# A change to a kernel

A Trainium2 kernel in raw Bass. Each change is traced through the code before it is run; then its result is given, and at the end why.

## The inputs

The reference program's inputs, by name, type and shape:

~~~text
L0_attn_x: float32 [2, 1024, 128]
L0_attn_Wq: float32 [128, 128]
L0_attn_bq: float32 [128]
L0_attn_Wk: float32 [128, 128]
L0_attn_bk: float32 [128]
L0_attn_Wv: float32 [128, 128]
L0_attn_bv: float32 [128]
L0_attn_Wp: float32 [128, 128]
L0_attn_bp: float32 [128]
L0_attn_rel_bias_table: float32 [32, 16]
L0_ffn_Wr: float32 [128, 8]
L0_ffn_norm_w: float32 [8, 128]
L0_ffn_Wg: float32 [8, 128, 256]
L0_ffn_Wu: float32 [8, 128, 256]
L0_ffn_Wd: float32 [8, 256, 128]
L0_ffn_f_norm: float32 [128]
L0_ffn_fWg: float32 [128, 64]
L0_ffn_fWu: float32 [128, 64]
L0_ffn_fWd: float32 [64, 128]
~~~

## The kernel

This version passes the check below. Parts that the changes do not touch are left out, as marked.

~~~python
from contextlib import ExitStack
import concourse.bass as bass
from concourse import mybir
F32 = mybir.dt.float32
BF16 = mybir.dt.bfloat16
U32 = mybir.dt.uint32
I32 = mybir.dt.int32
ALU = mybir.AluOpType
ACT = mybir.ActivationFunctionType
AX = mybir.AxisListType
P = 128
B, T, C = 2, 1024, 128
H, D = 16, 8
TPB = T // P
TT = B * TPB
HG = 4
NG = B * H // HG
CH = 4
NCH = TT // CH
CW = CH * P
NB = 32
NV = 3 * P
QK_ROWS = 9 * D
M_ROW = QK_ROWS
VW = 32
E_NUM, FF, F4, CAP = 8, 256, 64, 512
STACK_IN = 6 * 16
WARM_FIRST, WARM_STACK, WARM_SLOTS = 8, 8, 32
NBUF = 3
PBUF = 4
ROW = C + 4
SCALE = float(D) ** -0.5
LN_EPS, RMS_EPS = 1e-5, 1e-6
FAR = 1.0e6
BIG = 3.0e38
UNITS = [(0, 0), (0, 1), (0, 2), (0, 3), (1, 0), (1, 4), (1, 1), (1, 5), (1, 2), (1, 6), (1, 3), (1, 7)]
NU = len(UNITS)
SUNITS = [(0, (0, 1, 2, 3))] + [(t, hs) for t in (1, 2, 3) for hs in ((0, 1), (2, 3))] \
    + [(t, (g,)) for t in (4, 5, 6, 7) for g in range(HG)]
AV_LAG = 3
AV_AT = [0, 3, 1, 0, 4, 4, 3, 2, 3, 4, 3, 2]
Y_AT = (10, 4)
S_AT = [0, 0, 2, 3, 5, 7, 12, 13, 18, 21, 24, 25, 28, 30, 32, 34, 38, 40, 41, 44, 46, 48, 50]
M_AT = 58
def first_col(qb, kt):
    return max(0, kt - CH * qb) * P
def near(qb, kt):
    lo, hi = max(kt, CH * qb), min(kt + 2, CH * qb + CH)
    return (lo - CH * qb) * P, (hi - CH * qb) * P, (lo - kt) * P
NEAR = [n for n, u in enumerate(UNITS) if near(*u)[0] < near(*u)[1]]
NN = len(NEAR)
def s_offset(t, k):
    return k * (t + 1) * P if t < 2 else k * 512
SPANS = [(0, TPB), (TPB, TT)]
SPAN_ENDS = {end // CH - 1: i for i, (_, end) in enumerate(SPANS)}
SPAN_STARTS = {first: i for i, (first, _) in enumerate(SPANS)}
TOKENS_AT = {0: [("A", 0), ("A", 1)], 1: [("B", 0), ("B", 1)], 6: [("C", 0), ("C", 1)], 7: [("D", 0)],
             9: [("A", 2), ("X", 0), ("E", 0)], 10: [("NEAR", 10)], 11: [("NEAR", 11), ("B", 2)]}
LAST_NEAR = [10, 11]
N_FLIP = H * 2 * P // 512
TOKENS_LAST = [("A", 3), ("B", 3), ("F", 0), ("F", 1), ("C", 2), ("C", 3), ("D", 1), ("X", 1), ("E", 1),
# ... lines 62 to 78 left out
def plan(prev, do_s, do_t, last):
    out = []
    for n, item in enumerate(exp_plan(last) + [None]):
        if do_s:
            out += [("S", su) for su in range(len(SUNITS)) if S_AT[su] == n]
# ... lines 84 to 93 left out
    return out
def positive(v):
    return not isinstance(v, int) or v > 0
def layer_kernel(nc, x, Wq, bq, Wk, bk, Wv, bv, Wp, bp, table, Wr, norm_w, Wg, Wu, Wd, f_norm,
                 fWg, fWu, fWd, c_wide, c_onehot, c_mask, c_rows, c_ones, out):
    ctx = ExitStack()
    with ctx:
        def sb(name, shape, dt=F32):
            return ctx.enter_context(nc.sbuf_tensor(name, shape, dt))
        def sem(name):
            return ctx.enter_context(nc.semaphore(name))
        q_parts = nc.dram_tensor("q_parts", [NG, 3, D, HG * T], BF16, kind="Internal")
        k_parts = nc.dram_tensor("k_parts", [NG, 3, D, HG * T], BF16, kind="Internal")
        g_vec = nc.dram_tensor("g_vec", [H, NV], F32, kind="Internal")
        r_vec = nc.dram_tensor("r_vec", [H, NV], BF16, kind="Internal")
        slots = nc.dram_tensor("slots", [E_NUM * CAP, ROW], F32, kind="Internal")
        ps_slot = ctx.enter_context(nc.psum_tensor("ps_slot", [P, 2, 1024], F32))
        ps_st = ctx.enter_context(nc.psum_tensor("ps_st", [P, 3, 512], F32))
        ps_av = ctx.enter_context(nc.psum_tensor("ps_av", [P, 512], F32))
        wide = sb("wide", [P, 2 * T + 5 * P + E_NUM + TT])
        cos_t, sin_t = wide[:, 0:T], wide[:, T:2 * T]
        ident = wide[:, 2 * T:2 * T + P]
        below = wide[:, 2 * T + P:2 * T + 2 * P]
        swap = wide[:, 2 * T + 2 * P:2 * T + 4 * P]
        flip = wide[:, 2 * T + 4 * P:2 * T + 5 * P]
        expert_no = wide[:, 2 * T + 5 * P:2 * T + 5 * P + E_NUM]
# ... lines 120 to 136 left out
        newton = sb("newton", [P, 4, TT])
        q_stack = sb("q_stack", [P, NBUF, HG, T], BF16)
        k_stack = sb("k_stack", [P, NBUF, HG, T], BF16)
        v_all = sb("v_all", [P, NG, TPB * HG * D])
# ... lines 141 to 164 left out
        uT = wide[:, 0:TT * P]
        u_rows = f_all[:, 0:TT * ROW].rearrange("p (t c) -> p t c", c=ROW)
        small = f_all[:, TT * ROW:TT * ROW + 57 * TT]
        v_flat = v_all[:, :, :].rearrange("p a b -> p (a b)")
        yT = [v_flat[:, i * CW:(i + 1) * CW] for i in range(2)]
        f_act = [v_flat[:, (2 + i) * CW:(3 + i) * CW] for i in range(2)] + yT
        x1 = x_sb
        def stack_floats(st, buf, n):
            return st[:, buf, :, :].rearrange("p g t -> p (g t)").bitcast(F32).rearrange("p (e f) -> p e f", e=n)
        wg_all, wu_all = stack_floats(q_stack, 2, E_NUM), stack_floats(k_stack, 2, E_NUM)
        wd_all = stack_floats(k_stack, 0, 2 * E_NUM)
        def col(i, n=1):
            return small[:, i * TT:(i + n) * TT].rearrange("p (t k) -> p t k", k=n)
        wgu = [pro[:, i * 512:(i + 1) * 512] for i in range(2)]
        e0 = 1024
        slot_in = [pro[:, e0 + i * 4 * ROW:e0 + (i + 1) * 4 * ROW].rearrange("p (j c) -> p j c", c=ROW) for i in range(2)]
        e1 = e0 + 8 * ROW
        slotT = [pro[:, e1 + i * 512:e1 + (i + 1) * 512] for i in range(2)]
        e2 = e1 + 1024
        gated = [pro[:, e2 + i * 1024:e2 + (i + 1) * 1024].rearrange("p (c n) -> p c n", c=2) for i in range(2)]
        e3 = e2 + 2048
        e_out = [pro[:, e3 + i * 512:e3 + (i + 1) * 512].rearrange("p (j c) -> p j c", c=C) for i in range(2)]
        tmp_g = y_raw[:, :, :]
        fw = sb("fw", [P, 2 * F4 + C])
        router = sb("router", [P, E_NUM])
        e_norm = sb("e_norm", [P, E_NUM])
        e_wt = sb("e_wt", [P, 2, 3, 4])
        e_row_tok = sb("e_row_tok", [P, 2, 4])
        e_tok = sb("e_tok", [P, 2, 4], U32)
        fn_col = sb("fn_col", [P, 1])
        slot_no = sb("slot_no", [P, 2, TT], U32)
        mx8 = sb("mx8", [P, TT, 8])
        ix8 = sb("ix8", [P, TT, 8], U32)
        sel_b = sb("sel_b", [P, TT * E_NUM], BF16)
        x_in = [sem(f"x_in{i}") for i in range(NCH)]
        w_in = sem("w_in")
        c_in = sem("c_in")
# ... lines 202 to 258 left out
        fw_in = sem("fw_in")
        fw_done = sem("fw_done")
        fgu_ps = sem("fgu_ps")
        f_gelu = sem("f_gelu")
        f_act_done = sem("f_act_done")
        f_ps = sem("f_ps")
        base1 = sem("base1")
        base_done = sem("base_done")
        init_out = sem("init_out")
        trash_out = sem("trash_out")
        dispatched = sem("dispatched")
        base_out = sem("base_out")
        ew_in = sem("ew_in")
        es_in = [sem(f"es_in{i}") for i in range(2)]
        ew_done = sem("ew_done")
        eT_ps = sem("eT_ps")
        eT_sb = sem("eT_sb")
        gu_ps = sem("gu_ps")
        e_gelu = sem("e_gelu")
        e_gated = sem("e_gated")
        eo_ps = sem("eo_ps")
        ewt = sem("ewt")
        ewt_done = sem("ewt_done")
        eo_done = sem("eo_done")
        added = sem("added")
        tile_seen = sem("tile_seen")
        stack_free = sem("stack_free")
        add_turn = sem("add_turn")
        slots_free = sem("slots_free")
        x_tiles = x.rearrange("b (t p) c -> p (b t) c", p=P)
        out_tiles = out[0:B * T, :].rearrange("(t p) c -> p t c", p=P)
        block = ctx.enter_context(nc.Block())
        def step_args(i):
            return [(2 + 3 * i + j, (2 + j) % NBUF, i + (2 + j) // NBUF) for j in range(3)]
        def slot_base(s):
            if isinstance(s, int) and s < 2:
                return 24 * s
            return 26 * s - 3
        def base_parity(s):
            return slot_base(s) % 2 if isinstance(s, int) else 1
        def flip_bank(j):
            return ps_st[:, j % 4, :] if j % 4 < 3 else ps_av[:, :]
        def load_tiles(eng, dst, vec):
            src = bass.AP(tensor=vec, offset=0, ap=[[1, P], [NV, H], [1, 2 * P]])
            eng.dma_start(dst[:, :].rearrange("p (h c) -> p h c", h=H), src).then_inc(toep_in, 16)
        def load_group(eng, dst, src, n, buf, sems):
            w = HG * 2 * P
            eng.dma_start(dst[:, buf, :, :].rearrange("p g c -> p (g c)"),
                          src[:, bass.ds((n % (H // HG)) * w, w)]).then_inc(sems[buf], 16)
        @block.sync
        def _(sp):
            for c in range(NCH):
                sp.dma_start(x_sb[:, c * CH:(c + 1) * CH, :], x_tiles[:, c * CH:(c + 1) * CH, :]).then_inc(x_in[c], 16)
                if c == 1:
                    for i, w in enumerate((Wq, Wk, Wv, Wp)):
                        sp.dma_start(w_attn[:, i, :], w[:, :]).then_inc(w_in, 16)
            def store_parts(c):
                for i, dst in enumerate((q_parts, k_parts)):
                    sp.wait_ge(part_lo, 2 * c + i + 1)
                    for a in range(3):
                        n0, tok = (c // 2) * 4, (c % 2) * CW
                        ap = bass.AP(tensor=dst, offset=(n0 * 3 + a) * HG * D * T + tok,
                                     ap=[[3 * HG * D * T, 4], [T, HG * D], [1, CW]])
                        sp.dma_start(ap, part_f[i][c % 2][:, a, :]).then_inc(parts_out[i][c % 2], 16)
            sp.dma_start(bp_row[:, :], bass.AP(tensor=bp.tensor, offset=0, ap=[[0, P], [1, C]])).then_inc(late_in, 16)
            sp.dma_start(e_norm[:, :], norm_w.rearrange("e h -> h e"), allow_slow_non_contiguous=True).then_inc(late_in, 16)
            sp.dma_start(router[:, :], Wr[:, :]).then_inc(late_in, 16)
# ... lines 326 to 340 left out
            def load_stack(n, buf):
                for a in range(3):
                    sp.dma_start(q_stack[24 * a:24 * a + 24, buf, :, :].rearrange("p g t -> p (g t)"),
                                 bass.AP(tensor=q_parts, offset=n * (3 * HG * D * T) + a * (HG * D * T),
                                         ap=[[0, 3], [HG * T, D], [1, HG * T]])).then_inc(stack_in[buf], 16)
                sp.dma_start(k_stack[0:QK_ROWS, buf, :, :].rearrange("p g t -> p (g t)"),
                             bass.AP(tensor=k_parts, offset=n * (3 * HG * D * T),
                                     ap=[[0, 3], [HG * T, 3 * D], [1, HG * T]])).then_inc(stack_in[buf], 16)
                sp.dma_start(q_stack[M_ROW:M_ROW + 3, buf, :, :].rearrange("p g t -> p (g t)").bitcast(F32),
                             c_ones[3:6, 0:HG * T // 2]).then_inc(stack_in[buf], 16)
                load_group(sp, b_grp, b_all, n, buf, stack_in)
            for i in range(2):
                for j in range(2):
                    sp.wait_ge(parts_out[i][j], 1 * 48)
            sp.wait_ge(toep_in, 32)
            load_stack(0, 0)
            load_stack(1, 1)
            store_parts(2)
            store_parts(3)
            for e in range(E_NUM):
                sp.dma_start(slots[e * CAP:(e + 1) * CAP, :], c_rows[:, :]).then_inc(init_out, 16)
            sp.dma_start(out[B * T:B * T + CAP, :], c_rows[:, 0:C]).then_inc(trash_out, 16)
            for i in range(2):
                for j in range(2):
                    sp.wait_ge(parts_out[i][j], 2 * 48)
            def step(s, buf, fill, more=True):
                if more:
                    if positive(48 * (s - 1)):
                        sp.wait_ge(near_done, NN * (s - 1))
                        sp.sem_inc(stack_free, 1)
                    load_stack((s + 1) % NG, (buf + 1) % NBUF)
                    load_group(sp, f_grp, f_all, s + 1, (buf + 1) % NBUF, factors_in)
                sp.wait_ge(mrows_sb, s + 1)
                sp.dma_start(q_stack[M_ROW:M_ROW + 3, buf, :, :].rearrange("a g (t p) -> a (g t) p", p=P),
                             max_rows[:, :]).then_inc(mrows_in, 16)
            step(0, 0, 0, more=False)
            sp.wait_ge(flip_sb, N_FLIP)
            step(1, 1, 0)
            for s in range(2, NG):
                step(s, s % NBUF, s // NBUF, more=(s + 1 < NG))
            sp.wait_ge(near_done, NN * (NG - 1))
            for dst, src in ((wg_all, Wg), (wu_all, Wu)):
                sp.dma_start(dst, src.rearrange("e h f -> h e f")).then_inc(ew_in, 16)
            sp.dma_start(wd_all, Wd.rearrange("e (c p) h -> p (e c) h", p=P)).then_inc(ew_in, 16)
            def load_slots(e, i):
                src = slots[bass.ds(e * CAP, CAP), :].rearrange("(p j) c -> p j c", j=4)
                sp.dma_start(slot_in[i], src).then_inc(es_in[i], 16)
            sp.wait_ge(dispatched, 2 * TT * 16)
            load_slots(0, 0)
            load_slots(1, 1)
            sp.wait_ge(base_done, TT)
            sp.dma_start(out_tiles, x1[:, :, :]).then_inc(base_out, 16)
            def more_slots(e, i):
                sp.wait_ge(ewt_done, 2 * (e - 1))
                sp.sem_inc(slots_free, 1)
                load_slots(e, i)
            with sp.Fori(0, E_NUM // 2 - 1) as k:
                for i in range(2):
                    more_slots(2 * k + 2 + i, i)
        @block.gpsimd
        def _(pool):
            pool.memset(ones_b[:, :], 1.0).then_inc(const_b, 1)
            flat = [st[:, :, :, :].rearrange("p a b c -> p (a b c)").bitcast(F32) for st in (q_stack, k_stack)]
            pool.memset(flat[0], 0.0).then_inc(zeroed, 1)
            pool.wait_ge(w_in, 64)
            for i in range(2):
                src = w_attn[:, i, :].rearrange("p (n g d) -> p n d g", g=HG, d=D)
                plain = w_attn[:, 4 + i, :].rearrange("p (n d g) -> p n d g", g=HG, d=D)
                other = w_attn[:, 6 + i, :].rearrange("p (n d g) -> p n d g", g=HG, d=D)
# ... lines 410 to 416 left out
            pool.memset(v_grp[:, :, :, :, D:D + 1], 1.0).then_inc(fixed, 1)
            for c in range(NCH):
                for i in range(2):
                    pool.wait_ge(part_hi, 2 * c + i + 1)
                    if c >= 1:
                        pool.wait_ge(part_lo, 2 * (c - 1) + i + 1)
                    pool.tensor_tensor(qk_rest[i], qk_f[i], part_f[i][c % 2][:, 0, :], ALU.subtract).then_inc(rest_done, 1)
                for i in range(2):
                    pool.wait_ge(part_mid, 2 * c + i + 1)
                    pool.tensor_tensor(part_f[i][c % 2][:, 2, :], qk_rest[i], part_f[i][c % 2][:, 1, :],
                                       ALU.subtract).then_inc(part_lo, 1)
            pool.wait_ge(late_in, 64)
            pool.wait_ge(xn_done, TT)
            bp_all = bass.AP(tensor=bp_row, offset=0, ap=[[C, P], [0, TT], [1, C]])
            pool.tensor_tensor(x_sb[:, :, :], x_sb[:, :, :], bp_all, ALU.add).then_inc(xb_done, 1)
            def step(s, buf, fill, last=False):
                fbuf = (buf - 1) % NBUF
                pool.wait_ge(factors_in[fbuf], 16 * (fill + 1))
                for r, u in enumerate(NEAR):
                    if last and u in LAST_NEAR:
                        continue
                    qb, kt = UNITS[u]
                    lo, hi, fo = near(qb, kt)
                    pr = probs[:, u % PBUF, :, lo:hi]
                    pool.wait_ge(exp_done, 48 * (s - 1) + HG * (u + 1))
                    if fo == 0:
                        diag = probs[:, u % PBUF, :, lo:lo + P]
                        pool.sem_inc(tile_seen, 1)
                        pool.affine_select(out=diag, in_=diag, compare_op=ALU.is_ge, fill=0.0, base=0,
                                           pattern=[[0, HG], [1, P]], channel_multiplier=-1).then_inc(masked, 1)
                        pool.wait_ge(masked, TPB * (s - 1) + kt + 1)
                    pool.tensor_tensor(pr, pr, f_grp[:, fbuf, :, fo:fo + hi - lo], ALU.mult).then_inc(near_done, 1)
            step(1, 1, 0)
            with pool.Fori(0, 2) as i:
                for j, (s, buf, _) in enumerate(step_args(i)):
                    step(s, buf, i + (1 + j) // NBUF)
            step(NG, NG % NBUF, (NG - 1) // NBUF, last=True)
            pool.wait_ge(init_out, 16 * E_NUM)
            for t in range(TT):
                if t in SPAN_STARTS:
                    pool.wait_ge(rows_ready, SPAN_STARTS[t] + 1)
                for k in range(2):
                    pool.indirect_dma_start(slots[:, :], bass.IndirectOffsetOnAxis(ap=slot_no[:, k, t:t + 1], axis=0),
                                            u_rows[:, t, :], None, bounds_check=E_NUM * CAP - 1,
                                            oob_is_err=False).then_inc(dispatched, 16)
            pool.wait_ge(base_out, 16)
            pool.wait_ge(trash_out, 16)
            def add_rows(e, i):
                pool.wait_ge(eo_done, 5 * (e + 1))
                if positive(e):
                    pool.wait_ge(added, 64 * e)
                    pool.sem_inc(add_turn, 1)
                for j in range(4):
                    pool.indirect_dma_start(out[:, :], bass.IndirectOffsetOnAxis(ap=e_tok[:, i, j:j + 1], axis=0),
                                            e_out[i][:, j, :], None, bounds_check=B * T + CAP - 1,
                                            oob_is_err=True, compute_op=ALU.add).then_inc(added, 16)
            add_rows(0, 0)
            add_rows(1, 1)
            with pool.Fori(1, E_NUM // 2) as k:
                for i in range(2):
                    add_rows(2 * k + i, i)
            pool.wait_ge(added, 64 * E_NUM)
        @block.scalar
        def _(act):
            act.dma_start(wide[:, 2 * T:], c_wide[:, 2 * T:]).then_inc(c_in, 16)
            act.dma_start(bcol[:, 0:1], bq.rearrange("(p a) -> p a", a=1)).then_inc(c_in, 16)
            act.dma_start(bcol[:, 1:2], bk.rearrange("(p a) -> p a", a=1)).then_inc(c_in, 16)
            act.dma_start(onehot[:, :], c_onehot[:, :]).then_inc(t_in, 16)
            act.dma_start(tab[:, :], table[:, :]).then_inc(t_in, 16)
            act.dma_start(vmask[:, :, :], c_mask[:, :, :]).then_inc(t_in, 16)
            act.dma_start(wide[:, 0:2 * T], c_wide[:, 0:2 * T]).then_inc(rope_in, 16)
            act.dma_start(bv_row[:, :], bass.AP(tensor=bv.tensor, offset=0, ap=[[0, P], [1, C]])).then_inc(rope_in, 16)
            def copy_xnT(c):
                act.wait_ge(xnT_ps, c + 1)
                if c >= 2:
                    act.wait_ge(v_ps, c - 1)
                act.activation(xnT[c % 2], ps_av[:, :], ACT.Copy).then_inc(xnT_sb, 1)
            act.wait_ge(vec_ps, 2)
            act.activation(g_sb, ps_st[0:H, 1, 0:NV], ACT.Exp, scale=SCALE).then_inc(vec_exp, 1)
            copy_xnT(0)
            for c in range(NCH):
                for i in range(2):
                    act.wait_ge(rope_done, 2 * c + i + 1)
                    if c >= 2:
                        act.wait_ge(parts_out[i][c % 2], 48 * (c // 2))
                    act.activation(part_f[i][c % 2][:, 0, :], qk_f[i], ACT.Copy).then_inc(part_hi, 1)
                    if i == 0 and c + 1 < NCH:
                        copy_xnT(c + 1)
                for i in range(2):
                    act.wait_ge(rest_done, 2 * c + i + 1)
                    act.activation(part_f[i][c % 2][:, 1, :], qk_rest[i], ACT.Copy).then_inc(part_mid, 1)
            def copy_v(n, buf):
                act.activation(v_grp[:, buf, :, :, 0:D],
                               v_all[:, bass.ds(n, 1), :].rearrange("p a (t g d) -> p (a t) g d", g=HG, d=D),
                               ACT.Copy).then_inc(v_copied, 1)
            def token_exp(b):
                act.wait_ge(ex_ready, b + 1)
                part = col(16, 9)[:, SPANS[b][0]:SPANS[b][1], :]
                act.activation(part, part, ACT.Exp).then_inc(ex_done, 1)
            def step(s, buf, fill, prev=True, do_s=True, last=False):
                for what in plan(prev, do_s, True, last):
                    if what[0] == "X":
                        token_exp(what[1])
                    if what[0] == "M":
                        copy_v(s, buf)
                    if what[0] == "ST":
                        u, g = what[1:]
                        qb, kt = UNITS[u]
                        c0 = first_col(qb, kt)
                        if g == 0 and (u >= PBUF or positive(NU * (s - 1))):
                            act.wait_ge(av_done, NU * (s - 1) + u - PBUF + 1)
                        n = HG * u + g
                        act.wait_ge(scores, 48 * (s - 1) + n + 1)
                        act.activation(probs[:, u % PBUF, g, c0:512], ps_st[:, n % 3, c0:512], ACT.Exp,
                                       scale=SCALE).then_inc(exp_done, 1)
                    if what[0] == "EVAC":
                        qb, back = what[1:]
                        act.wait_ge(av_done, NU * (s + back) - (NU - 4 if qb == 0 else 0))
                        old = 2 * (s + back - 1) + (1 if qb else -1)
                        if positive(old):
                            act.wait_ge(y_rcp_done, old)
                        act.activation(y_raw[:, qb, :], ps_av[:, :], ACT.Copy).then_inc(y_evac, 1)
# ... lines 539 to 543 left out
            load_group(act, f_grp, f_all, 1, 1, factors_in)
            act.wait_ge(part_lo, 2 * NCH)
            for i in range(2):
                for j in range(2):
                    act.wait_ge(parts_out[i][j], 48 * NCH // 2)
            act.wait_ge(vec_out, 32)
            act.wait_ge(v_done, NCH)
            act.wait_ge(fixed, 1)
            copy_v(0, 0)
# ... lines 553 to 565 left out
            def turned(e, i):
                act.wait_ge(eT_ps, e + 1)
                if positive(e - 1):
                    act.wait_ge(gu_ps, 2 * (e - 1))
                act.activation(slotT[i], ps_slot[:, 0, i * 512:(i + 1) * 512], ACT.Copy).then_inc(eT_sb, 1)
            def gelu(e, c):
                act.wait_ge(gu_ps, 2 * e + c + 1)
                if positive(2 * e + c - 1):
                    act.wait_ge(e_gated, 2 * e + c - 1)
                act.activation(tmp_g[:, c, :], ps_st[:, c, :], ACT.Gelu).then_inc(e_gelu, 1)
            act.wait_ge(f_act_done, NCH)
            turned(0, 0)
            gelu(0, 0)
# ... lines 579 to 594 left out
        def _(pe):
            def keep_warm(n):
                some = wide[:, 2 * T:2 * T + 2 * P].bitcast(BF16)
                with pe.Fori(0, n):
                    pe.matmul(ps_av[:, :], ones_b[:, :], some, start=True, stop=True)
# ... lines 600 to 612 left out
            def turn_xn(c):
                pe.wait_ge(xn_done, CH * (c + 1))
                if c >= 1:
                    pe.wait_ge(xnT_sb, c)
                for t in range(CH):
                    mm = pe.transpose(ps_av[:, t * P:(t + 1) * P], xn[c % 2][:, t, :], ident)
                mm.then_inc(xnT_ps, 1)
# ... lines 620 to 679 left out
                            pe.wait_ge(slot_used, unit_at["C", tile // CH] + 1)
# ... lines 681 to 693 left out
            def step(s, buf, fill, prev=True, do_s=True, do_t=True, last=False):
# ... lines 695 to 762 left out
                return k + n_slot
            pe.wait_ge(rope_half, 4 * NCH)
            pe.wait_ge(v_done, NCH)
            pe.wait_ge(vec_done, 2)
            pe.wait_ge(toep_in, 32)
            pe.wait_ge(ones_in, 16)
            pe.wait_ge(xnT_sb, NCH)
            keep_warm(WARM_STACK)
            step(0, 0, 0, prev=False, do_t=False)
# ... lines 772 to 802 left out
            def turn(e, i, n):
                pe.wait_ge(es_in[i], 16 * (n + 1))
                if positive(e - 1):
                    pe.wait_ge(eT_sb, e - 1)
                for j in range(4):
                    mm = pe.transpose(ps_slot[:, 0, i * 512 + j * P:i * 512 + (j + 1) * P], slot_in[i][:, j, 0:C], ident)
                mm.then_inc(eT_ps, 1)
            def gate_up(e, i, c):
                pe.wait_ge(eT_sb, e + 1)
                pe.wait_ge(ew_done, 2 * (e + 1))
                if positive(2 * e + c - 1):
                    pe.wait_ge(e_gated, 2 * e + c - 1)
                pe.matmul(ps_st[:, c, :], wgu[i][:, c * P:(c + 1) * P], slotT[i], start=True, stop=True)
                up = ps_st[:, 2, :] if c == 0 else ps_av[:, :]
                pe.matmul(up, wgu[i][:, FF + c * P:FF + (c + 1) * P], slotT[i], start=True,
                          stop=True).then_inc(gu_ps, 1)
            def down(e, i):
                pe.wait_ge(e_gated, 2 * (e + 1))
                for j in range(4):
                    for c in range(2):
                        mm = pe.matmul(ps_slot[:, 1, i * 512 + j * C:i * 512 + (j + 1) * C],
                                       gated[i][:, c, j * P:(j + 1) * P],
                                       wd_all[:, bass.ds(2 * e + c, 1), :].rearrange("p a c -> p (a c)"),
                                       start=(c == 0), stop=(c == 1))
                mm.then_inc(eo_ps, 1)
            keep_warm(WARM_SLOTS)
            pe.wait_ge(base_done, TT // 2)
            turn(0, 0, 0)
            gate_up(0, 0, 0)
            turn(1, 1, 0)
            gate_up(0, 0, 1)
            pe.wait_ge(base_done, TT)
            with pe.Fori(0, E_NUM // 2 - 1) as k:
                gate_up(2 * k + 1, 1, 0)
# ... lines 837 to 848 left out
        def _(dve):
# ... lines 850 to 854 left out
            def after(ins):
                own[0] += 1
                ins.then_inc(in_order, 1)
                dve.wait_ge(in_order, own[0])
            def rsqrt(dst, v, t):
                after(dve.tensor_scalar(dst.bitcast(U32), v.bitcast(U32), 1, None, ALU.logical_shift_right))
                after(dve.tensor_scalar(dst.bitcast(I32), dst.bitcast(I32), -1.0, float(0x5F3759DF), ALU.mult, ALU.add))
                for _ in range(3):
                    after(dve.tensor_tensor(t, dst, dst, ALU.mult))
                    after(dve.scalar_tensor_tensor(out=t, in0=t, scalar=-0.5, in1=v, op0=ALU.mult, op1=ALU.mult))
                    after(dve.scalar_tensor_tensor(out=dst, in0=t, scalar=1.5, in1=dst, op0=ALU.add, op1=ALU.mult))
            stat_count = [0]
            def norm_stats(src, tiles):
                for t in tiles:
                    dve.bn_stats(stats[:, t, :], src[:, t, :]).then_inc(st_done, 1)
                stat_count[0] += len(tiles)
                dve.wait_ge(st_done, stat_count[0])
                for t in tiles:
                    dve.bn_aggr(mv[:, t, :], stats[:, t, :]).then_inc(mv_done, 1)
                dve.wait_ge(mv_done, stat_count[0])
            def first_norm(tiles):
                norm_stats(x_sb, tiles)
                r, n = slice(tiles[0], tiles[-1] + 1), len(tiles)
                after(dve.tensor_scalar(newton[:, 0, 0:n], mv[:, r, 1], LN_EPS, None, ALU.add))
                rsqrt(rstd[:, 0, r], newton[:, 0, 0:n], newton[:, 1, 0:n])
            def normalise(c):
                if c >= 2:
                    dve.wait_ge(xnT_ps, c - 1)
                for t in range(CH):
                    tile = c * CH + t
                    dve.tensor_scalar(xn[c % 2][:, t, :], x_sb[:, tile, :], mv[:, tile, 0:1], rstd[:, 0, tile:tile + 1],
                                      ALU.subtract, ALU.mult).then_inc(xn_done, 1)
            dve.wait_ge(x_in[0], 16)
            dve.wait_ge(x_in[1], 16)
# ... lines 889 to 893 left out
            dve.tensor_tensor(g_sb, g_sb, vmask[:, 0, :], ALU.mult).then_inc(vec_done, 1)
            dve.tensor_tensor(r_sb, ps_st[0:H, 2, 0:NV], vmask[:, 1, :], ALU.add).then_inc(vec_done, 1)
            dve.wait_ge(bswap_ps, 1)
            dve.tensor_copy(bcol_perm[:, :], ps_st[:, 0, 0:4]).then_inc(bswap_sb, 1)
# ... lines 898 to 902 left out
            for c in range(NCH):
                tok = (c % 2) * CW
                for i in range(2):
# ... lines 906 to 909 left out
                    dve.scalar_tensor_tensor(out=rope_a, in0=ps_slot[:, i, 0:512], scalar=bcol_perm[:, i:i + 1],
                                             in1=cos_t[:, tok:tok + CW], op0=ALU.add, op1=ALU.mult).then_inc(rope_half, 1)
                    dve.scalar_tensor_tensor(out=rope_b, in0=ps_slot[:, i, 512:1024], scalar=bcol_perm[:, 2 + i:3 + i],
                                             in1=sin_t[:, tok:tok + CW], op0=ALU.add, op1=ALU.mult).then_inc(rope_half, 1)
                    dve.wait_ge(rope_half, 2 * n + 2)
                    if c >= 1:
                        dve.wait_ge(rest_done, 2 * (c - 1) + i + 1)
                    dve.tensor_tensor(qk_f[i], rope_a, rope_b, ALU.add).then_inc(rope_done, 1)
                if c + 2 < NCH:
                    normalise(c + 2)
# ... lines 920 to 922 left out
                dve.tensor_tensor(dst, ps_st[:, 0, :].rearrange("p (t n c) -> p t n c", t=CH, n=4),
                                  bass.AP(tensor=bv_row, offset=0, ap=[[C, P], [0, CH], [HG * D, 4], [1, HG * D]]),
                                  ALU.add).then_inc(v_done, 1)
            def step(s, buf, fill, prev=True, do_s=True, do_t=True, last=False):
                k, slot = slot_base(s), base_parity(s)
                n_slot, n_max = 0, 0
                for what in plan(prev, do_s, do_t, last):
# ... lines 930 to 942 left out
                    elif what[0] == "S":
# ... lines 944 to 952 left out
                        if n_max == len(SUNITS):
# ... lines 954 to 956 left out
                            dve.wait_ge(msplit, 4 * s + 1)
                            dve.tensor_tensor(max_rest[:, :], flat, max_parts[:, 0, :], ALU.subtract).then_inc(msplit, 1)
                            dve.wait_ge(msplit, 4 * s + 2)
                            dve.tensor_copy(max_parts[:, 1, :], max_rest[:, :]).then_inc(msplit, 1)
                            dve.wait_ge(msplit, 4 * s + 3)
                            dve.tensor_tensor(max_parts[:, 2, :], max_rest[:, :], max_parts[:, 1, :],
                                              ALU.subtract).then_inc(msplit, 1)
                    elif what[0] == "M":
                        dve.wait_ge(slot_full, k + n_slot + 1)
# ... lines 966 to 986 left out
            def wide_col(a, n):
                return bass.AP(tensor=a.tensor, offset=a.offset, ap=[list(d) for d in a.ap[:-1]] + [[0, n]])
            RINV, W1, W2, S1, OVF, IDX1, IDX2, BASE1, BASE2, POS1, POS2, O1, O2, SUM = range(14)
            EXPS, ONE1, ONE2, LG = 16, 25, 33, 41
            def token_unit(what, k, slot):
# ... lines 992 to 996 left out
                elif kind == "B":
                    x_c = x_sb[:, c * CH:(c + 1) * CH, :]
                    dve.wait_ge(xb_done, 1)
                    dve.tensor_tensor(x_c, src.rearrange("p (t c) -> p t c", t=CH), x_c, ALU.add).then_inc(slot_used, 1)
                    dve.wait_ge(slot_used, k + 1)
                    norm_stats(x_sb, range(c * CH, (c + 1) * CH))
# ... lines 1003 to 1014 left out
            def second_norm(first, end):
                r, n = slice(first, end), end - first
                v, t = newton[:, 0:2, 0:n], newton[:, 2:4, 0:n]
                dve.tensor_scalar(v[:, 0, :], mv[:, r, 1], LN_EPS, None, ALU.add)
                after(dve.tensor_scalar(v[:, 1, :], mv[:, r, 1], 1.0 + RMS_EPS, LN_EPS * RMS_EPS, ALU.mult, ALU.add))
                rsqrt(rstd[:, :, r], v, t)
                for i in range(first, end):
                    dve.tensor_scalar(u_rows[:, i, 0:C], x_sb[:, i, :], mv[:, i, 0:1], rstd[:, 1, i:i + 1],
                                      ALU.subtract, ALU.mult).then_inc(u_done, 1)
                rinv = small[:, RINV * TT:(RINV + 1) * TT][:, r]
                after(dve.tensor_tensor(t[:, 0, :], rstd[:, 0, r], rstd[:, 1, r], ALU.mult))
                after(dve.tensor_tensor(rinv, t[:, 0, :], v[:, 1, :], ALU.mult))
            def views(b):
                r = slice(*SPANS[b])
                return (lambda i: small[:, i * TT:(i + 1) * TT][:, r],
                        lambda i: small[:, i * TT:(i + 1) * TT][:, r].rearrange("p (t a) -> p t a", a=1),
                        lambda i: col(i, 8)[:, r, :])
            def choose(b, k, logits):
# ... lines 1033 to 1054 left out
                dve.tensor_tensor(sel_b[:, first * E_NUM:end * E_NUM].rearrange("p (t e) -> p t e", e=E_NUM),
                                  arr8(ONE1), arr8(ONE2), ALU.add).then_inc(sel_done, 1)
                urow = u_rows[:, r, :]
                for idx_i in (IDX1, IDX2):
# ... lines 1059 to 1061 left out
            def probabilities(b):
                arr, arr3, arr8 = views(b)
                r = slice(*SPANS[b])
                dve.wait_ge(ex_done, b + 1)
                after(dve.tensor_reduce(arr(SUM), col(EXPS, 9)[:, r, 0:8], AX.X, ALU.add))
                after(dve.reciprocal(arr(W1), arr(SUM)))
                after(dve.tensor_tensor(arr3(W2), col(EXPS, 9)[:, r, 8:9], arr3(W1), ALU.mult))
# ... lines 1069 to 1100 left out
            dve.wait_ge(late_in, 64)
            dve.tensor_scalar(fw[:, 0:2 * F4], fw[:, 0:2 * F4], fn_col[:, 0:1], None, ALU.mult).then_inc(fw_done, 1)
            k = step(NG, NG % NBUF, 0, do_s=False, last=True)
            for what in TOKENS_LAST:
# ... lines 1105 to 1107 left out
            def arr(i):
                return small[:, i * TT:(i + 1) * TT]
            def arr3(i):
                return small[:, i * TT:(i + 1) * TT].rearrange("p (t a) -> p t a", a=1)
            def fallback_act(c):
                dve.wait_ge(f_gelu, c + 1)
                up = ps_st[0:F4, 1, :] if c % 2 == 0 else ps_av[0:F4, :]
                dve.tensor_tensor(f_act[c][0:F4, :], tmp_g[0:F4, c % 2, :], up, ALU.mult).then_inc(f_act_done, 1)
            for c in (0, 1):
                fallback_act(c)
            after(dve.tensor_tensor(arr3(S1), u_rows[:, :, C:C + 1], u_rows[:, :, C + 1:C + 2], ALU.add))
            after(dve.tensor_scalar(arr(S1), arr(S1), 1.0, None, ALU.add))
            after(dve.tensor_tensor(arr(S1), arr(S1), arr(RINV), ALU.mult))
            for t in range(TT):
                dve.scalar_tensor_tensor(out=x1[:, t, :], in0=u_rows[:, t, 0:C], scalar=arr(S1)[:, t:t + 1],
                                         in1=x1[:, t, :], op0=ALU.mult, op1=ALU.add).then_inc(base1, 1)
                if t in (CH, 2 * CH):
                    fallback_act(1 + t // CH)
            dve.wait_ge(f_ps, NCH)
            for t in range(TT):
                dve.wait_ge(base1, t + 1)
                dve.scalar_tensor_tensor(out=x1[:, t, :], in0=ps_slot[:, t // 8, (t % 8) * C:(t % 8 + 1) * C],
                                         scalar=arr(OVF)[:, t:t + 1], in1=x1[:, t, :], op0=ALU.mult,
                                         op1=ALU.add).then_inc(base_done, 1)
            def fold_norm(e, i):
                if positive(e - 1):
                    dve.wait_ge(gu_ps, 2 * (e - 1))
                for half, src in ((0, wg_all), (1, wu_all)):
                    dve.tensor_scalar(wgu[i][:, half * FF:(half + 1) * FF],
                                      src[:, bass.ds(e, 1), :].rearrange("p a f -> p (a f)"),
                                      e_norm[:, bass.ds(e, 1)], None, ALU.mult).then_inc(ew_done, 1)
            def weights_of_rows(e, i, n):
                dve.wait_ge(es_in[i], 16 * (n + 1))
                dve.wait_ge(eT_ps, e + 1)
                if positive(e - 1):
                    dve.wait_ge(eo_done, 5 * (e - 1))
                a1, a2 = slot_in[i][:, :, C], slot_in[i][:, :, C + 1]
                dve.tensor_copy(e_row_tok[:, i, :], slot_in[i][:, :, C + 3]).then_inc(ewt, 1)
                dve.tensor_scalar(e_wt[:, i, 0, :], slot_in[i][:, :, C + 2], expert_no[:, bass.ds(e, 1)], None,
                                  ALU.is_equal).then_inc(ewt, 1)
                dve.tensor_tensor(e_wt[:, i, 1, :], a1, a2, ALU.subtract).then_inc(ewt, 1)
                dve.wait_ge(ewt, 3 * e + 3)
                dve.tensor_tensor(e_wt[:, i, 2, :], e_wt[:, i, 0, :], e_wt[:, i, 1, :], ALU.mult).then_inc(ewt_done, 1)
                dve.wait_ge(ewt_done, 2 * e + 1)
                dve.tensor_tensor(e_wt[:, i, 2, :], e_wt[:, i, 2, :], a2, ALU.add).then_inc(ewt_done, 1)
                dve.wait_ge(ewt_done, 2 * e + 2)
            def gate(e, i, c):
                dve.wait_ge(e_gelu, 2 * e + c + 1)
                up = ps_st[:, 2, :] if c == 0 else ps_av[:, :]
                dve.tensor_tensor(gated[i][:, c, :], tmp_g[:, c, :], up, ALU.mult).then_inc(e_gated, 1)
            def scale_rows(e, i):
                dve.wait_ge(eo_ps, e + 1)
                if positive(e - 1):
                    dve.wait_ge(added, 64 * (e - 1))
                dve.tensor_copy(e_tok[:, i, :], e_row_tok[:, i, :]).then_inc(eo_done, 1)
                for j in range(4):
                    dve.tensor_scalar(e_out[i][:, j, :], ps_slot[:, 1, i * 512 + j * C:i * 512 + (j + 1) * C], e_wt[:, i, 2, j:j + 1], None,
                                      ALU.mult).then_inc(eo_done, 1)
            dve.wait_ge(ew_in, 48)
            fold_norm(0, 0)
            fold_norm(1, 1)
            weights_of_rows(0, 0, 0)
            gate(0, 0, 0)
            weights_of_rows(1, 1, 0)
            gate(0, 0, 1)
            fold_norm(2, 0)
            gate(1, 1, 0)
            scale_rows(0, 0)
            gate(1, 1, 1)
            weights_of_rows(2, 0, 1)
            fold_norm(3, 1)
            gate(2, 0, 0)
            scale_rows(1, 1)
            gate(2, 0, 1)
            weights_of_rows(3, 1, 1)
            with dve.Fori(1, E_NUM // 2 - 1) as k:
                fold_norm(2 * k + 2, 0)
                gate(2 * k + 1, 1, 0)
                scale_rows(2 * k, 0)
                gate(2 * k + 1, 1, 1)
                weights_of_rows(2 * k + 2, 0, k + 1)
                fold_norm(2 * k + 3, 1)
                gate(2 * k + 2, 0, 0)
                scale_rows(2 * k + 1, 1)
                gate(2 * k + 2, 0, 1)
                weights_of_rows(2 * k + 3, 1, k + 1)
            gate(E_NUM - 1, 1, 0)
            scale_rows(E_NUM - 2, 0)
            gate(E_NUM - 1, 1, 1)
            scale_rows(E_NUM - 1, 1)
def shape_constants():
    import math
    import numpy as np
    inv = (1.0 / np.float32(10000.0) ** (np.arange(0, D, 2, dtype=np.float32) / np.float32(D))).astype(np.float32)
    ang = np.arange(T, dtype=np.float32)[None, :] * inv[:, None]
    d_of = (np.arange(P) % (HG * D)) // HG
    ang = ang[d_of % (D // 2)]
    sign = np.where(d_of < D // 2, -1.0, 1.0)[:, None]
    k, m = np.arange(P)[:, None], np.arange(P)[None, :]
    head = m // (HG * D) * HG + m % HG
    d_m = (m % (HG * D)) // HG
    plain, swap = k == head * D + d_m, k == head * D + (d_m + D // 2) % D
    wide = np.concatenate([np.cos(ang), np.sin(ang) * sign, k == m, k < m, plain, swap, k + m == P - 1,
                           np.broadcast_to(np.arange(E_NUM), (P, E_NUM)),
                           np.arange(TT)[None, :] * P + k], axis=1).astype(np.float32)
    def bucket(n):
        big = 16 + int(math.log(max(n, 1) / 16) / math.log(8) * 16) if n >= 16 else n
        return min(big, NB - 1)
    onehot = np.zeros((NB, 2, NV), np.float32)
    mask = np.zeros((H, 2, NV), np.float32)
    for y in range(NV):
        for v, n in ((0, y - (P - 1)), (1, 2 * P - 1 - y)):
            if n >= 0:
                onehot[bucket(n), v, y] += 1
                onehot[NB - 1, v, y] -= 1
                mask[:, v, y] = 1 - v
            else:
                mask[:, v, y] = -1e30 * v
    rows = np.zeros((CAP, ROW), np.float32)
    rows[:, C + 2] = -1
    rows[:, C + 3] = B * T + np.arange(CAP)
    ones = np.repeat(np.array([0x3F803F80, 0], np.uint32), 3)[:, None]
    ones = np.ascontiguousarray(np.broadcast_to(ones, (6, NBUF * HG * T // 2))).view(np.float32)
    return {"c_wide": wide, "c_onehot": onehot.reshape(NB, 2 * NV), "c_mask": mask, "c_rows": rows, "c_ones": ones}
_INS = ["L0_attn_x", "L0_attn_Wq", "L0_attn_bq", "L0_attn_Wk", "L0_attn_bk", "L0_attn_Wv", "L0_attn_bv",
        "L0_attn_Wp", "L0_attn_bp", "L0_attn_rel_bias_table", "L0_ffn_Wr", "L0_ffn_norm_w", "L0_ffn_Wg",
        "L0_ffn_Wu", "L0_ffn_Wd", "L0_ffn_f_norm", "L0_ffn_fWg", "L0_ffn_fWu", "L0_ffn_fWd"]
def kernel(**inputs):
    import numpy as _np
    import concourse.bacc as _bacc
    from concourse import mybir as _mybir
    from concourse.bass_utils import run_bass_kernel_spmd as _run
    nc = _bacc.Bacc("TRN2", target_bir_lowering=False, num_devices=1)
    arrays, args = {}, []
    for name, a in [(n, inputs[n]) for n in _INS] + list(shape_constants().items()):
        a = _np.ascontiguousarray(a)
        arrays[f"in_{name}_dram"] = a
        args.append(nc.dram_tensor(f"in_{name}_dram", a.shape, _mybir.dt.from_np(a.dtype), kind="ExternalInput").ap())
    args.append(nc.dram_tensor("out_0_dram", (B * T + CAP, C), _mybir.dt.float32, kind="ExternalOutput").ap())
# ... lines 1247 to 1250 left out
~~~

## The check

Each version is built for the chip and then run in the instruction-level simulator with its race detector on. The run must end, and the outputs must be finite and agree with the reference within bounds. A version can fail by a data race, a semaphore race, a deadlock, NaN or inf, wrong values, a read of memory that it has not written, or a refusal by the build. The simulator fills memory that was never written with NaN and refuses most reads of bytes that still belong to an earlier tile. The race detector takes semaphore waits and drains, with what follows from them, as order. Queue order serves between TensorE's matmuls and transposes, except in the row-tile case below; on another engine it does not order a compute instruction's write after an earlier compute instruction's read, whatever the distance. It also counts as data races, when nothing orders them, two engines on one PSUM bank and 32-partition quadrant, reads included; two matmuls from different row tiles of one tiling mode into one bank and quadrant; and two Pool instructions in which different Q7 cores both read or both write the same 16 partitions, the cores being counted from each operand's start partition. A wait on an engine's compute instruction covers its earlier compute instructions. Most reads of SBUF or PSUM bytes last written under another tensor's name are refused, padding included.

## Change 1, to the kernel above

~~~diff
--- before.py
+++ after.py
@@ -107,6 +107,7 @@
         g_vec = nc.dram_tensor("g_vec", [H, NV], F32, kind="Internal")
         r_vec = nc.dram_tensor("r_vec", [H, NV], BF16, kind="Internal")
         slots = nc.dram_tensor("slots", [E_NUM * CAP, ROW], F32, kind="Internal")
+        parts = nc.dram_tensor("parts", [2 * (B * T + 2 * CAP), C], F32, kind="Internal")
         ps_slot = ctx.enter_context(nc.psum_tensor("ps_slot", [P, 2, 1024], F32))
         ps_st = ctx.enter_context(nc.psum_tensor("ps_st", [P, 3, 512], F32))
         ps_av = ctx.enter_context(nc.psum_tensor("ps_av", [P, 512], F32))
@@ -173,6 +174,7 @@
             return st[:, buf, :, :].rearrange("p g t -> p (g t)").bitcast(F32).rearrange("p (e f) -> p e f", e=n)
         wg_all, wu_all = stack_floats(q_stack, 2, E_NUM), stack_floats(k_stack, 2, E_NUM)
         wd_all = stack_floats(k_stack, 0, 2 * E_NUM)
+        both = q_stack[:, 0:2, :, :].rearrange("p a b c -> p (a b c)").bitcast(F32).rearrange("p (t k c) -> p t k c", k=2, c=C)
         def col(i, n=1):
             return small[:, i * TT:(i + n) * TT].rearrange("p (t k) -> p t k", k=n)
         wgu = [pro[:, i * 512:(i + 1) * 512] for i in range(2)]
@@ -265,9 +267,12 @@
         base1 = sem("base1")
         base_done = sem("base_done")
         init_out = sem("init_out")
-        trash_out = sem("trash_out")
+        zero_out = sem("zero_out")
         dispatched = sem("dispatched")
-        base_out = sem("base_out")
+        both_in = [sem(f"both_in{i}") for i in range(NCH)]
+        first_added = sem("first_added")
+        sum_done = sem("sum_done")
+        out_done = sem("out_done")
         ew_in = sem("ew_in")
         es_in = [sem(f"es_in{i}") for i in range(2)]
         ew_done = sem("ew_done")
@@ -280,10 +285,9 @@
         ewt = sem("ewt")
         ewt_done = sem("ewt_done")
         eo_done = sem("eo_done")
-        added = sem("added")
+        scattered = [sem(f"scattered{i}") for i in range(2)]
         tile_seen = sem("tile_seen")
         stack_free = sem("stack_free")
-        add_turn = sem("add_turn")
         slots_free = sem("slots_free")
         x_tiles = x.rearrange("b (t p) c -> p (b t) c", p=P)
         out_tiles = out[0:B * T, :].rearrange("(t p) c -> p t c", p=P)
@@ -357,9 +361,8 @@
             load_stack(1, 1)
             store_parts(2)
             store_parts(3)
-            for e in range(E_NUM):
-                sp.dma_start(slots[e * CAP:(e + 1) * CAP, :], c_rows[:, :]).then_inc(init_out, 16)
-            sp.dma_start(out[B * T:B * T + CAP, :], c_rows[:, 0:C]).then_inc(trash_out, 16)
+            for e in range(0, E_NUM, 2):
+                sp.dma_start(slots[e * CAP:(e + 2) * CAP, :], c_rows[:, :]).then_inc(init_out, 16)
             for i in range(2):
                 for j in range(2):
                     sp.wait_ge(parts_out[i][j], 2 * 48)
@@ -378,6 +381,9 @@
             step(1, 1, 0)
             for s in range(2, NG):
                 step(s, s % NBUF, s // NBUF, more=(s + 1 < NG))
+                if s == 2:
+                    for e in range(B * T // CAP):
+                        sp.dma_start(parts[2 * e * CAP:2 * (e + 1) * CAP, :], c_rows[:, 0:C]).then_inc(zero_out, 16)
             sp.wait_ge(near_done, NN * (NG - 1))
             for dst, src in ((wg_all, Wg), (wu_all, Wu)):
                 sp.dma_start(dst, src.rearrange("e h f -> h e f")).then_inc(ew_in, 16)
@@ -388,8 +394,6 @@
             sp.wait_ge(dispatched, 2 * TT * 16)
             load_slots(0, 0)
             load_slots(1, 1)
-            sp.wait_ge(base_done, TT)
-            sp.dma_start(out_tiles, x1[:, :, :]).then_inc(base_out, 16)
             def more_slots(e, i):
                 sp.wait_ge(ewt_done, 2 * (e - 1))
                 sp.sem_inc(slots_free, 1)
@@ -397,6 +401,17 @@
             with sp.Fori(0, E_NUM // 2 - 1) as k:
                 for i in range(2):
                     more_slots(2 * k + 2 + i, i)
+            for i in range(2):
+                sp.wait_ge(scattered[i], 64 * E_NUM // 2)
+            pairs = parts[0:2 * B * T, :].rearrange("(t p k) c -> p t k c", p=P, k=2)
+            for c in range(NCH):
+                r = slice(c * CH, (c + 1) * CH)
+                sp.dma_start(both[:, r, :, :], pairs[:, r, :, :]).then_inc(both_in[c], 16)
+            for c in range(NCH):
+                r = slice(c * CH, (c + 1) * CH)
+                sp.wait_ge(sum_done, c + 1)
+                sp.dma_start(out_tiles[:, r, :], x1[:, r, :]).then_inc(out_done, 16)
+            sp.wait_ge(out_done, 16 * NCH)
         @block.gpsimd
         def _(pool):
             pool.memset(ones_b[:, :], 1.0).then_inc(const_b, 1)
@@ -451,7 +466,7 @@
                 for j, (s, buf, _) in enumerate(step_args(i)):
                     step(s, buf, i + (1 + j) // NBUF)
             step(NG, NG % NBUF, (NG - 1) // NBUF, last=True)
-            pool.wait_ge(init_out, 16 * E_NUM)
+            pool.wait_ge(init_out, 16 * E_NUM // 2)
             for t in range(TT):
                 if t in SPAN_STARTS:
                     pool.wait_ge(rows_ready, SPAN_STARTS[t] + 1)
@@ -459,23 +474,17 @@
                     pool.indirect_dma_start(slots[:, :], bass.IndirectOffsetOnAxis(ap=slot_no[:, k, t:t + 1], axis=0),
                                             u_rows[:, t, :], None, bounds_check=E_NUM * CAP - 1,
                                             oob_is_err=False).then_inc(dispatched, 16)
-            pool.wait_ge(base_out, 16)
-            pool.wait_ge(trash_out, 16)
-            def add_rows(e, i):
-                pool.wait_ge(eo_done, 5 * (e + 1))
-                if positive(e):
-                    pool.wait_ge(added, 64 * e)
-                    pool.sem_inc(add_turn, 1)
+            pool.wait_ge(zero_out, 16 * (B * T // CAP))
+            def scatter_rows(e, i):
+                pool.wait_ge(eo_done, 6 * (e + 1))
                 for j in range(4):
-                    pool.indirect_dma_start(out[:, :], bass.IndirectOffsetOnAxis(ap=e_tok[:, i, j:j + 1], axis=0),
-                                            e_out[i][:, j, :], None, bounds_check=B * T + CAP - 1,
-                                            oob_is_err=True, compute_op=ALU.add).then_inc(added, 16)
-            add_rows(0, 0)
-            add_rows(1, 1)
-            with pool.Fori(1, E_NUM // 2) as k:
-                for i in range(2):
-                    add_rows(2 * k + i, i)
-            pool.wait_ge(added, 64 * E_NUM)
+                    pool.indirect_dma_start(parts[:, :], bass.IndirectOffsetOnAxis(ap=e_tok[:, i, j:j + 1], axis=0),
+                                            e_out[i][:, j, :], None, bounds_check=2 * (B * T + 2 * CAP) - 1,
+                                            oob_is_err=True).then_inc(scattered[i], 16)
+            for e in range(E_NUM):
+                scatter_rows(e, e % 2)
+            for i in range(2):
+                pool.wait_ge(scattered[i], 64 * E_NUM // 2)
         @block.scalar
         def _(act):
             act.dma_start(wide[:, 2 * T:], c_wide[:, 2 * T:]).then_inc(c_in, 16)
@@ -1140,9 +1149,10 @@
                 dve.wait_ge(es_in[i], 16 * (n + 1))
                 dve.wait_ge(eT_ps, e + 1)
                 if positive(e - 1):
-                    dve.wait_ge(eo_done, 5 * (e - 1))
+                    dve.wait_ge(eo_done, 6 * (e - 1))
                 a1, a2 = slot_in[i][:, :, C], slot_in[i][:, :, C + 1]
-                dve.tensor_copy(e_row_tok[:, i, :], slot_in[i][:, :, C + 3]).then_inc(ewt, 1)
+                dve.tensor_scalar(e_row_tok[:, i, :], slot_in[i][:, :, C + 3], 2.0, 1.0, ALU.mult,
+                                  ALU.add).then_inc(ewt, 1)
                 dve.tensor_scalar(e_wt[:, i, 0, :], slot_in[i][:, :, C + 2], expert_no[:, bass.ds(e, 1)], None,
                                   ALU.is_equal).then_inc(ewt, 1)
                 dve.tensor_tensor(e_wt[:, i, 1, :], a1, a2, ALU.subtract).then_inc(ewt, 1)
@@ -1155,10 +1165,12 @@
                 dve.wait_ge(e_gelu, 2 * e + c + 1)
                 up = ps_st[:, 2, :] if c == 0 else ps_av[:, :]
                 dve.tensor_tensor(gated[i][:, c, :], tmp_g[:, c, :], up, ALU.mult).then_inc(e_gated, 1)
-            def scale_rows(e, i):
+            def scale_rows(e, i, n):
                 dve.wait_ge(eo_ps, e + 1)
-                if positive(e - 1):
-                    dve.wait_ge(added, 64 * (e - 1))
+                if positive(n):
+                    dve.wait_ge(scattered[i], 64 * n)
+                dve.tensor_tensor(e_row_tok[:, i, :], e_row_tok[:, i, :], e_wt[:, i, 0, :], ALU.subtract).then_inc(eo_done, 1)
+                dve.wait_ge(eo_done, 6 * e + 1)
                 dve.tensor_copy(e_tok[:, i, :], e_row_tok[:, i, :]).then_inc(eo_done, 1)
                 for j in range(4):
                     dve.tensor_scalar(e_out[i][:, j, :], ps_slot[:, 1, i * 512 + j * C:i * 512 + (j + 1) * C], e_wt[:, i, 2, j:j + 1], None,
@@ -1172,29 +1184,36 @@
             gate(0, 0, 1)
             fold_norm(2, 0)
             gate(1, 1, 0)
-            scale_rows(0, 0)
+            scale_rows(0, 0, 0)
             gate(1, 1, 1)
             weights_of_rows(2, 0, 1)
             fold_norm(3, 1)
             gate(2, 0, 0)
-            scale_rows(1, 1)
+            scale_rows(1, 1, 0)
             gate(2, 0, 1)
             weights_of_rows(3, 1, 1)
             with dve.Fori(1, E_NUM // 2 - 1) as k:
                 fold_norm(2 * k + 2, 0)
                 gate(2 * k + 1, 1, 0)
-                scale_rows(2 * k, 0)
+                scale_rows(2 * k, 0, k)
                 gate(2 * k + 1, 1, 1)
                 weights_of_rows(2 * k + 2, 0, k + 1)
                 fold_norm(2 * k + 3, 1)
                 gate(2 * k + 2, 0, 0)
-                scale_rows(2 * k + 1, 1)
+                scale_rows(2 * k + 1, 1, k)
                 gate(2 * k + 2, 0, 1)
                 weights_of_rows(2 * k + 3, 1, k + 1)
             gate(E_NUM - 1, 1, 0)
-            scale_rows(E_NUM - 2, 0)
+            scale_rows(E_NUM - 2, 0, E_NUM // 2 - 1)
             gate(E_NUM - 1, 1, 1)
-            scale_rows(E_NUM - 1, 1)
+            scale_rows(E_NUM - 1, 1, E_NUM // 2 - 1)
+            for c in range(NCH):
+                r = slice(c * CH, (c + 1) * CH)
+                dve.wait_ge(both_in[c], 16)
+                dve.tensor_tensor(both[:, r, 0, :], both[:, r, 0, :], both[:, r, 1, :], ALU.add).then_inc(first_added, 1)
+                dve.wait_ge(base_done, TT)
+                dve.wait_ge(first_added, c + 1)
+                dve.tensor_tensor(x1[:, r, :], x1[:, r, :], both[:, r, 0, :], ALU.add).then_inc(sum_done, 1)
 def shape_constants():
     import math
     import numpy as np
@@ -1223,9 +1242,9 @@
                 mask[:, v, y] = 1 - v
             else:
                 mask[:, v, y] = -1e30 * v
-    rows = np.zeros((CAP, ROW), np.float32)
+    rows = np.zeros((2 * CAP, ROW), np.float32)
     rows[:, C + 2] = -1
-    rows[:, C + 3] = B * T + np.arange(CAP)
+    rows[:, C + 3] = B * T + np.arange(2 * CAP)
     ones = np.repeat(np.array([0x3F803F80, 0], np.uint32), 3)[:, None]
     ones = np.ascontiguousarray(np.broadcast_to(ones, (6, NBUF * HG * T // 2))).view(np.float32)
     return {"c_wide": wide, "c_onehot": onehot.reshape(NB, 2 * NV), "c_mask": mask, "c_rows": rows, "c_ones": ones}
~~~

### Trace

1. The diff, hunk by hunk.
 - New Internal DRAM tensor `parts`, [2*(2048+1024), 128] = 6144 rows.
 - New SBUF view `both` over `q_stack[:, 0:2]`.
 - Semaphores: `trash_out`, `base_out`, `added`, `add_turn` go; `zero_out`, `both_in[4]`, `first_added`, `sum_done`, `out_done`, `scattered[2]` come, net +6.
 - SP: `slots` is initialised by four DMAs of 1024 rows; the zero fill of the tail of `out` goes.
 - SP: four zero DMAs into `parts` after `step(2)`.
 - SP: the base store of `x1` goes; a load of `parts` pairs and four stores come at the end.
 - Pool: `init_out` threshold 64; accumulating `add_rows` become plain `scatter_rows`, unrolled over 8 experts.
 - DVE: `eo_done` counts 6 per expert; `e_row_tok` holds 2*token+1, less the first-choice flag; a final sum of two adds per chunk.
 - Constants: `c_rows` grows to 1024 rows.

2. Does `both` have the right size and place? `q_stack` is [P, 3, 4, 1024] BF16. Two buffers are 8192 bf16, which is 4096 fp32 = 16*2*128, so the rearrangement with k=2, c=128 gives t=16. Bytes 0 to 16383 of the row are used; `wg_all` is buffer 2 and starts at 16384. `wu_all` and `wd_all` lie in `k_stack`. The view belongs to `q_stack` itself, so no other name is involved.

3. Are buffers 0 and 1 still in use when `both` is loaded? Groups 6 and 7 occupy buffers 0 and 1, read by PE. SP loads after `sp.wait_ge(scattered[i], 64 * E_NUM // 2)` for both i. Those increments come from Pool DMAs issued behind `eo_done`, which DVE raises after `eo_ps`, which PE raises on expert matmuls issued after all attention work. A wait on an engine's compute instruction covers its earlier compute instructions, so the PE reads are done. The `load_stack` and `mrows_in` DMAs were needed by the scores of those groups. Some PE waits are in the left-out `step`, but the diff does not alter them. The chain closes this.

4. Initialisation of `slots`: e = 0, 2, 4, 6 writes rows e*512 to e*512+1023 from all 1024 rows of `c_rows`. That is 4*16 = 64 and `16 * E_NUM // 2` = 64. Widths are 132 on both sides. The token in an empty slot of expert e at position j is 2048 + (e%2)*512 + j.

5. Zeroing of `parts`: e = 0..3, rows 1024e to 1024e+1023, from `c_rows[:, 0:C]`, whose columns are zero. Rows 0 to 4095 are covered, which are exactly those that `pairs` reads. Pool waits `zero_out` for 16*4 = 64 before the first scatter. All four DMAs share the semaphore, but only the full total is waited for, as the Trainium skill's DMA page requires. The later read of `pairs` follows through `scattered`. No unwritten row is read.

6. Indices. `e_row_tok` = 2*tok + 1, then minus `e_wt[:, i, 0, :]`, which is 1 when column C+2 equals this expert. The first-choice copy goes to 2*tok, the second-choice copy to 2*tok+1. For an empty slot C+2 is -1, the flag is 0, and the row is at most 2*3071+1 = 6143; the bound is `2 * (B * T + 2 * CAP) - 1` = 6143. These fp32 integers are exact, and the copy to U32 stays. `pairs` takes row 2*(t*128+p)+k, which matches the token numbering t*P+p of `wide`.

7. Can two scatters hit one row unordered? Real rows are distinct by (token, choice). Empty rows of experts 0 and 1 are distinct: tokens 2048..2559 and 2560..3071. Experts 0 and 2 share empty rows. Scatter 2 waits for `eo_done` 18; DVE reaches 13 only after `dve.wait_ge(scattered[0], 64)` in `scale_rows(2, 0, 1)`. So expert 0 has landed. Experts 1 and 3 likewise, with n=1. Middle: `scale_rows(4, 0, 2)` waits 128; last: experts 6 and 7 wait 192. Distinct parity never collides, so the removed `added` chain is not needed: nothing accumulates any more.

8. Can a wait on `scattered[i]` be met by other increments? At the wait for 64*n only n experts of parity i have been issued, because expert 2n+i's scatter needs an `eo_done` raised after this wait. The wait is therefore met by those increments alone. The final 256 has nothing behind it.

9. `eo_done` counts. Expert e starts at 6e; subtract makes 6e+1, which DVE awaits; the copy to `e_tok` makes 6e+2; the four scales make 6e+6. Pool awaits 6*(e+1). `weights_of_rows(e)` awaits 6*(e-1), the end of expert e-2, so `e_row_tok`, `e_wt` and the old reads are finished before rewriting: e=2 waits 6, e=4 waits 18, e=7 waits 36. Does a remaining reader still use 5? The printed PE `down` waits on `e_gated` only, and `gate(e, i, 1)` follows `scale_rows(e-2)` in DVE order, so its PSUM bank is free. PE lines 837 to 848 and ACT lines 579 to 594 are left out.

10. DVE reads after writes on itself. The skill warns that the drain does not make these safe. The subtract's inputs were written under `ewt`, and `dve.wait_ge(ewt, 3 * e + 3)` covers both. The copy follows the `6 * e + 1` wait. `e_wt[:, i, 2, :]` is covered by `ewt_done`. `e_tok` and `e_out` are rewritten only after `scattered[i]`, so the DMA that read them has ended.

11. Final sum. Each `both_in[c]` belongs to one DMA and reaches 16. The in-place add is fp32 on SBUF, with both inputs at partition 0. `base_done` TT = 16 covers the writers of `x1`, `first_added` c+1 covers the first add, and `sum_done` c+1 lets SP store. c=0 waits 1, c=3 waits 4. `both` chunks are disjoint, so a later load does not touch a chunk being added.

12. Removed waits. SP's `base_done` wait went with the base store; who relied on it? `load_slots(2, 0)` follows `ewt_done` 2, raised by DVE after all `base_done` work and after `eT_ps` 1, so `slot_in` is free. Pool's `base_out` ordered the accumulation into `out`; Pool no longer writes `out`.

13. Is there a cycle? SP loads every slot group up to e=7 before waiting on `scattered`; DVE finishes `scale_rows(7)` before waiting on `both_in`; for its scatters Pool waits on DVE and on zero DMAs issued earlier. No loop of waits. SP ends at `out_done` 64, so the stores land.

14. Rows 2048 to 2559 of `out` are no longer written by anything. Does the check see them? `out_tiles` covers rows 0 to 2047, which is the whole [B, T, C] result. The return lines of `kernel` are left out. In the earlier version these rows were scratch and no part of the [B, T, C] layer output, so a comparison with the reference has to drop them. A finiteness test on the full tensor would meet NaN; no printed line shows one.

15. Weighing: no certain fault was found. The residual risks are the unwritten tail of `out` and left-out lines. The riskiest new access is the unaccumulated scatter into shared empty rows of `parts`, closed by `dve.wait_ge(scattered[i], 64 * n)` ahead of the `eo_done` that releases the next scatter of that parity. The reuse of `q_stack` buffers closes through `scattered`. The forecast is a pass.

Verdict before the run: it passes the check (chance of passing: 86 in 100).

### Result

The version passed the check. It also gave the right result on a Trainium2 chip.

## Why change 1 passed

A near version failed with a data race:

~~~text
RaceCondition: Single-core race (core 0)
WRITE(parts) without proper synchronization with prior op WRITE(parts) that updates scattered1 to 80, but this WRITE only waited on scattered1 >= 64. Both are SDMA packets (numbered per (queue, engine) ring, over the whole run, in the order their producers registered them): prior is packet #44 on SWDGE queue 0 (qPoolDynamic) engine 11; current is packet #48 on SWDGE queue 0 (qPoolDynamic) engine 11: same ring (engine 11), but no packet from #44 up to (not including) #48 carries DMB or WB, and a bit on the later packet itself orders nothing before it. Remedy: DMB or WB on the earlier packet (or [cut]
[cut]
~~~

From that version to this one (the hunks that bear on the fault; 2 others are left out):

~~~diff
--- before.py
+++ after.py
@@ -108,5 +108,5 @@
         r_vec = nc.dram_tensor("r_vec", [H, NV], BF16, kind="Internal")
         slots = nc.dram_tensor("slots", [E_NUM * CAP, ROW], F32, kind="Internal")
-        parts = nc.dram_tensor("parts", [2 * (B * T + CAP), C], F32, kind="Internal")
+        parts = nc.dram_tensor("parts", [2 * (B * T + 2 * CAP), C], F32, kind="Internal")
         ps_slot = ctx.enter_context(nc.psum_tensor("ps_slot", [P, 2, 1024], F32))
         ps_st = ctx.enter_context(nc.psum_tensor("ps_st", [P, 3, 512], F32))
@@ -362,6 +362,6 @@
             store_parts(2)
             store_parts(3)
-            for e in range(E_NUM):
-                sp.dma_start(slots[e * CAP:(e + 1) * CAP, :], c_rows[:, :]).then_inc(init_out, 16)
+            for e in range(0, E_NUM, 2):
+                sp.dma_start(slots[e * CAP:(e + 2) * CAP, :], c_rows[:, :]).then_inc(init_out, 16)
             for i in range(2):
                 for j in range(2):
@@ -475,10 +475,10 @@
                                             u_rows[:, t, :], None, bounds_check=E_NUM * CAP - 1,
                                             oob_is_err=False).then_inc(dispatched, 16)
-            pool.wait_ge(zero_out, 16 * (2 * B * T // CAP))
+            pool.wait_ge(zero_out, 16 * (B * T // CAP))
             def scatter_rows(e, i):
                 pool.wait_ge(eo_done, 6 * (e + 1))
                 for j in range(4):
                     pool.indirect_dma_start(parts[:, :], bass.IndirectOffsetOnAxis(ap=e_tok[:, i, j:j + 1], axis=0),
-                                            e_out[i][:, j, :], None, bounds_check=2 * (B * T + CAP) - 1,
+                                            e_out[i][:, j, :], None, bounds_check=2 * (B * T + 2 * CAP) - 1,
                                             oob_is_err=True).then_inc(scattered[i], 16)
             for e in range(E_NUM):
@@ -1243,7 +1243,7 @@
             else:
                 mask[:, v, y] = -1e30 * v
-    rows = np.zeros((CAP, ROW), np.float32)
+    rows = np.zeros((2 * CAP, ROW), np.float32)
     rows[:, C + 2] = -1
-    rows[:, C + 3] = B * T + np.arange(CAP)
+    rows[:, C + 3] = B * T + np.arange(2 * CAP)
     ones = np.repeat(np.array([0x3F803F80, 0], np.uint32), 3)[:, None]
     ones = np.ascontiguousarray(np.broadcast_to(ones, (6, NBUF * HG * T // 2))).view(np.float32)
~~~

It could most easily have broken in the empty slots. They are scattered too, to rows named by column C+3, and consecutive experts wait on different semaphores: `scale_rows(e, i, n)` waits only on `scattered[i]`, its own parity.

What keeps it right is `rows[:, C + 3] = B * T + np.arange(2 * CAP)` with the paired fill `slots[e * CAP:(e + 2) * CAP, :]`. Even experts get scratch tokens 2048 to 2559, odd ones 2560 to 3071. Two experts that share rows have the same parity, and the later one is issued behind `64 * n`.

The near version filled every expert from the same `CAP` rows, so empty slots at one position went to one `parts` row for all experts. Its message: the prior write takes `scattered1` to 80, which is expert 3's first scatter (64 + 16). The current write has only `scattered1 >= 64` behind it and is four packets later, likely expert 4's first scatter, which waits on `scattered[0]` at 128.

The deciding rule comes from the message and agrees with the Trainium skill's DMA page: the same ring does not order two writes when no packet from the earlier one on carries DMB or WB; the order that a kernel author has is a wait for the full completion count. Those rows lie above the 4096 that `pairs` reads, so harm to the result is unlikely; the near version on a chip: not run.

The trace in hindsight. Step 7 decided it: disjoint scratch tokens for experts 0 and 1, and `scattered[0]` at 64 before expert 2's scatter, 128 and 192 later. Those counts recompute, as do 6143 in step 6, 256 in step 8 and 6, 18 and 36 in step 9. 

Steps 3 and 9 rested partly on left-out PE and ACT lines, and step 14 on the left-out end of `kernel`. The pass settles the doubt of step 14: the unwritten rows 2048 to 2559 of `out` do not fail the check. The near version's fault is absent here.

To carry over. When an accumulating scatter chained by one semaphore becomes plain scatters tracked by one semaphore per buffer, list the destination rows of the padding entries as well, and check that any two scatters that can name the same row are ordered by a full completion wait.
